# Re-staged software pipeline of the first (mean-aggregation) layer: step order on Vector, Scalar and Tensor engines, transposes split from gather sums, shorter load lead

A Trainium2 kernel in raw Bass, reviewed for correctness before it was run.

## The reference

~~~python
import numpy as np
import jax
import jax.numpy as jnp
def _softmax(x, axis=-1):
    return jax.nn.softmax(x, axis=axis)
def _gelu(x):
    return jax.nn.gelu(x, approximate=True)
def _silu(x):
    return jax.nn.silu(x)
def _sigmoid(x):
    return jax.nn.sigmoid(x)
def _layernorm(x, axis=-1, eps=1e-05):
    m = jnp.mean(x, axis=axis, keepdims=True)
    v = jnp.var(x, axis=axis, keepdims=True)
    return (x - m) / jnp.sqrt(v + eps)
def _scatter_add(tgt, idx, src, axis=0):
    return tgt.at[idx].add(src)
def _segment_sum(src, seg, n):
    return jax.ops.segment_sum(src, seg, n)
kernel_name = 'mk_gnn_resnorm_d4_gnn_r64_590b6a'
def setup_inputs(seed: int=0):
    np.random.seed(seed)
    _w = jnp.asarray
    def _rec_inputs():
        import jax
        import jax.numpy as jnp
        _gk = jax.random.key(seed)
        x = -0.0002117 + 1 * jax.random.normal(jax.random.fold_in(_gk, 1), (50000, 256), jnp.float32)
        src = jax.random.randint(jax.random.fold_in(_gk, 2), (25000,), 0, 50000, jnp.int32)
        dst = jax.random.randint(jax.random.fold_in(_gk, 3), (25000,), 0, 50000, jnp.int32)
        _o = jnp.argsort(dst, stable=True)
        src = src[_o]
        dst = dst[_o]
        edge_type_16 = jax.random.randint(jax.random.fold_in(_gk, 13), (25000,), 0, 16, jnp.int32)
        edge_type_24 = jax.random.randint(jax.random.fold_in(_gk, 14), (25000,), 0, 24, jnp.int32)
        edge_weight = jax.random.uniform(jax.random.fold_in(_gk, 15), (25000,), jnp.float32, 0.0, 1)
        return (x, src, dst, edge_type_16, edge_type_24, edge_weight)
    x, src, dst, edge_type_16, edge_type_24, edge_weight = _rec_inputs()
    def _L0_gnn_setup():
        import jax, jax.numpy as jnp
        import numpy as np
        N = 100000
        E = 50000
        F = 256
        O = 256
        EPS = 1e-05
        key = jax.random.key(seed)
        k0, k1, k2, k3, k4 = jax.random.split(key, 5)
        x = jax.random.normal(k0, (N, F), dtype=jnp.float32)
        edge_row = jax.random.randint(k1, (E,), 0, N, dtype=jnp.int32)
        edge_col = jax.random.randint(k2, (E,), 0, N, dtype=jnp.int32)
        edge_weight = jax.random.uniform(k3, (E,), dtype=jnp.float32)
        bound = float(np.sqrt(6.0 / (O + 2 * F)))
        W = jax.random.uniform(k4, (O, 2 * F), minval=-bound, maxval=bound, dtype=jnp.float32)
        gamma = jnp.ones((O,), dtype=jnp.float32)
        beta = jnp.zeros((O,), dtype=jnp.float32)
        return {'x': x, 'W': W, 'gamma': gamma, 'beta': beta, 'edge_weight': edge_weight, 'edge_row': edge_row, 'edge_col': edge_col}
    _L0_gnn_all = _L0_gnn_setup()
    _L0_gnn_in = {k: v for k, v in _L0_gnn_all.items() if k in ('W', 'gamma', 'beta')}
    del _L0_gnn_all
    def _L1_gnn_setup():
        import jax, jax.numpy as jnp
        import numpy as np
        NUM_BLOCKS = 64
        def rgcn_layer(x, src, dst, edge_type, W, root, bias):
            N, d = x.shape
            xj = x[src]
            out0 = x @ root + bias
            def body(out, inputs):
                r, Wr = inputs
                mask = (edge_type == r).astype(x.dtype)
                s = jax.ops.segment_sum(xj * mask[:, None], dst, num_segments=N)
                cnt = jax.ops.segment_sum(mask, dst, num_segments=N)
                h = s / jnp.maximum(cnt, 1.0)[:, None]
                hb = h.reshape(N, NUM_BLOCKS, d // NUM_BLOCKS)
                out = out + jnp.einsum('nbi,bio->nbo', hb, Wr).reshape(N, d)
                return (out, None)
            R = W.shape[0]
            out, _ = jax.lax.scan(body, out0, (jnp.arange(R), W))
            return out
        key = jax.random.key(seed)
        ks = jax.random.split(key, 9)
        N, d, R, E = (50000, 256, 16, 12500)
        db = d // NUM_BLOCKS
        return {'node_emb': jax.random.normal(ks[0], (N, d), jnp.float32), 'edge_index': jax.random.randint(ks[1], (2, E), 0, N), 'edge_type': jax.random.randint(ks[2], (E,), 0, R), 'W1': jax.random.normal(ks[3], (R, NUM_BLOCKS, db, db), jnp.float32) * 0.1, 'root1': jax.random.normal(ks[4], (d, d), jnp.float32) * 0.05, 'bias1': jnp.zeros((d,), jnp.float32), 'W2': jax.random.normal(ks[5], (R, NUM_BLOCKS, db, db), jnp.float32) * 0.1, 'root2': jax.random.normal(ks[6], (d, d), jnp.float32) * 0.05, 'bias2': jnp.zeros((d,), jnp.float32)}
    _L1_gnn_all = _L1_gnn_setup()
    _L1_gnn_in = {k: v for k, v in _L1_gnn_all.items() if k in ('W1', 'root1', 'bias1', 'W2', 'root2', 'bias2')}
    del _L1_gnn_all
    def _L2_gnn_setup():
        import jax, jax.numpy as jnp
        import numpy as np
        N_ENT, N_REL, C, E = (100000, 24, 256, 300000)
        key = jax.random.key(seed)
        k1, k2, k3, k4, k5, k6 = jax.random.split(key, 6)
        return {'entity_emb': jax.random.normal(k1, (N_ENT, C), dtype=jnp.float32) * 0.1, 'relation_emb': jax.random.normal(k2, (N_REL, C), dtype=jnp.float32) * 0.1, 'fc_w': jax.random.normal(k3, (C, 2 * C), dtype=jnp.float32) * 0.05, 'fc_b': jax.random.normal(k4, (C,), dtype=jnp.float32) * 0.01, 'edge_index': jax.random.randint(k5, (2, E), 0, N_ENT, dtype=jnp.int32), 'edge_type': jax.random.randint(k6, (E,), 0, N_REL, dtype=jnp.int32), 'n_hops': 2}
    _L2_gnn_all = _L2_gnn_setup()
    _L2_gnn_in = {k: v for k, v in _L2_gnn_all.items() if k in ('relation_emb', 'fc_w', 'fc_b')}
    del _L2_gnn_all
    def _L3_gnn_setup():
        import jax, jax.numpy as jnp
        import numpy as np
        N_NODES = 100000
        N_EDGES = 50000
        DIM = 256
        LEAKY_SLOPE = 0.2
        EPS = 1e-12
        key = jax.random.key(seed)
        ks = jax.random.split(key, 8)
        embeddings = jax.random.normal(ks[0], (N_NODES, DIM), dtype=jnp.float32)
        edge_src = jax.random.randint(ks[1], (N_EDGES,), 0, N_NODES, dtype=jnp.int32)
        edge_dst = jax.random.randint(ks[2], (N_EDGES,), 0, N_NODES, dtype=jnp.int32)
        edge_val = jax.random.uniform(ks[3], (N_EDGES,), dtype=jnp.float32) / 32.0
        scale = 1.0 / np.sqrt(DIM)
        W1 = jax.random.normal(ks[4], (DIM, DIM), dtype=jnp.float32) * scale
        b1 = jax.random.normal(ks[5], (DIM,), dtype=jnp.float32) * 0.01
        W2 = jax.random.normal(ks[6], (DIM, DIM), dtype=jnp.float32) * scale
        b2 = jax.random.normal(ks[7], (DIM,), dtype=jnp.float32) * 0.01
        return {'embeddings': embeddings, 'edge_src': edge_src, 'edge_dst': edge_dst, 'edge_val': edge_val, 'W1': W1, 'b1': b1, 'W2': W2, 'b2': b2}
    _L3_gnn_all = _L3_gnn_setup()
    _L3_gnn_in = {k: v for k, v in _L3_gnn_all.items() if k in ('W1', 'b1', 'W2', 'b2')}
    del _L3_gnn_all
    return {'x': x, 'src': src, 'dst': dst, 'edge_type_16': edge_type_16, 'edge_type_24': edge_type_24, 'edge_weight': edge_weight, 'L0_gnn_W': _L0_gnn_in['W'], 'L0_gnn_gamma': _L0_gnn_in['gamma'], 'L0_gnn_beta': _L0_gnn_in['beta'], 'L1_gnn_W1': _L1_gnn_in['W1'], 'L1_gnn_root1': _L1_gnn_in['root1'], 'L1_gnn_bias1': _L1_gnn_in['bias1'], 'L1_gnn_W2': _L1_gnn_in['W2'], 'L1_gnn_root2': _L1_gnn_in['root2'], 'L1_gnn_bias2': _L1_gnn_in['bias2'], 'L2_gnn_relation_emb': _L2_gnn_in['relation_emb'], 'L2_gnn_fc_w': _L2_gnn_in['fc_w'], 'L2_gnn_fc_b': _L2_gnn_in['fc_b'], 'L3_gnn_W1': _L3_gnn_in['W1'], 'L3_gnn_b1': _L3_gnn_in['b1'], 'L3_gnn_W2': _L3_gnn_in['W2'], 'L3_gnn_b2': _L3_gnn_in['b2']}
def reference(x, src, dst, edge_type_16, edge_type_24, edge_weight, L0_gnn_W, L0_gnn_gamma, L0_gnn_beta, L1_gnn_W1, L1_gnn_root1, L1_gnn_bias1, L1_gnn_W2, L1_gnn_root2, L1_gnn_bias2, L2_gnn_relation_emb, L2_gnn_fc_w, L2_gnn_fc_b, L3_gnn_W1, L3_gnn_b1, L3_gnn_W2, L3_gnn_b2):
    import jax
    import jax.numpy as jnp
    def _L0_gnn_ref(x, W, gamma, beta, edge_weight, edge_row, edge_col):
        import jax, jax.numpy as jnp
        import numpy as np
        N = 100000
        E = 50000
        F = 256
        O = 256
        EPS = 1e-05
        agg = jax.ops.segment_sum(edge_weight[:, None] * x[edge_col], edge_row, num_segments=x.shape[0])
        support = jnp.concatenate([agg, x], axis=1)
        out = support @ W.T
        mu = jnp.mean(out, axis=-1, keepdims=True)
        var = jnp.mean(jnp.square(out - mu), axis=-1, keepdims=True)
        out = (out - mu) * jax.lax.rsqrt(var + EPS) * gamma + beta
        return jax.nn.relu(out)
    def _L1_gnn_ref(node_emb, edge_index, edge_type, W1, root1, bias1, W2, root2, bias2):
        import jax, jax.numpy as jnp
        import numpy as np
        NUM_BLOCKS = 64
        def rgcn_layer(x, src, dst, edge_type, W, root, bias):
            N, d = x.shape
            xj = x[src]
            out0 = x @ root + bias
            def body(out, inputs):
                r, Wr = inputs
                mask = (edge_type == r).astype(x.dtype)
                s = jax.ops.segment_sum(xj * mask[:, None], dst, num_segments=N)
                cnt = jax.ops.segment_sum(mask, dst, num_segments=N)
                h = s / jnp.maximum(cnt, 1.0)[:, None]
                hb = h.reshape(N, NUM_BLOCKS, d // NUM_BLOCKS)
                out = out + jnp.einsum('nbi,bio->nbo', hb, Wr).reshape(N, d)
                return (out, None)
            R = W.shape[0]
            out, _ = jax.lax.scan(body, out0, (jnp.arange(R), W))
            return out
        src, dst = (edge_index[0], edge_index[1])
        x = jax.nn.relu(rgcn_layer(node_emb, src, dst, edge_type, W1, root1, bias1))
        x = rgcn_layer(x, src, dst, edge_type, W2, root2, bias2)
        return x
    def _L2_gnn_ref(entity_emb, relation_emb, fc_w, fc_b, edge_index, edge_type, n_hops):
        import jax, jax.numpy as jnp
        import numpy as np
        N_ENT, N_REL, C, E = (100000, 24, 256, 300000)
        N = entity_emb.shape[0]
        head, tail = (edge_index[0], edge_index[1])
        rel_e = relation_emb[edge_type]
        def agg(x):
            a_input = jnp.concatenate([x[head], x[tail]], axis=-1)
            e = jnp.sum((a_input @ fc_w.T + fc_b) * rel_e, axis=-1)
            e = jnp.where(e > 0, e, 0.2 * e)
            m = jax.ops.segment_max(e, head, num_segments=N)
            ex = jnp.exp(e - jax.lax.stop_gradient(m)[head])
            denom = jax.ops.segment_sum(ex, head, num_segments=N)
            w = ex / denom[head]
            agg_emb = jax.ops.segment_sum(x[tail] * w[:, None], head, num_segments=N)
            return agg_emb + x
        x = entity_emb
        res = entity_emb
        for _ in range(n_hops):
            x = agg(x)
            norm = jnp.maximum(jnp.linalg.norm(x, axis=-1, keepdims=True), 1e-12)
            x = x / norm
            res = res + x
        return x
    def _L3_gnn_ref(embeddings, edge_src, edge_dst, edge_val, W1, b1, W2, b2):
        import jax, jax.numpy as jnp
        import numpy as np
        N_NODES = 100000
        N_EDGES = 50000
        DIM = 256
        LEAKY_SLOPE = 0.2
        EPS = 1e-12
        ego_emb = embeddings @ W1.T + b1
        messages = edge_val[:, None] * embeddings[edge_src]
        neighbor_emb = jax.ops.segment_sum(messages, edge_dst, num_segments=embeddings.shape[0])
        interaction_emb = neighbor_emb * embeddings
        side_emb = (neighbor_emb + interaction_emb) @ W2.T + b2
        out = ego_emb + side_emb
        out = jnp.where(out >= 0, out, LEAKY_SLOPE * out)
        norm = jnp.sqrt(jnp.sum(out * out, axis=1, keepdims=True))
        return out / jnp.maximum(norm, EPS)
    edge_index = jnp.stack([src, dst])
    x = _layernorm(x + _L0_gnn_ref(x, L0_gnn_W, L0_gnn_gamma, L0_gnn_beta, edge_weight, src, dst), axis=-1)
    x = _layernorm(x + _L1_gnn_ref(x, edge_index, edge_type_16, L1_gnn_W1, L1_gnn_root1, L1_gnn_bias1, L1_gnn_W2, L1_gnn_root2, L1_gnn_bias2), axis=-1)
    x = _layernorm(x + _L2_gnn_ref(x, L2_gnn_relation_emb, L2_gnn_fc_w, L2_gnn_fc_b, edge_index, edge_type_24, 2), axis=-1)
    x = _layernorm(x + _L3_gnn_ref(x, src, dst, edge_weight, L3_gnn_W1, L3_gnn_b1, L3_gnn_W2, L3_gnn_b2), axis=-1)
    return x
_drawn_inputs = setup_inputs
def setup_inputs(seed=0):
    import zlib
    import numpy as np
    out = dict(_drawn_inputs(seed))
    spreads = {'L0_gnn_gamma': (1.0, 0.2),
     'L0_gnn_beta': (0.0, 0.1),
     'L1_gnn_bias1': (0.0, 0.1),
     'L1_gnn_bias2': (0.0, 0.1)}
    factors = {'L2_gnn_relation_emb': 200.0,
     'L2_gnn_fc_w': 200.0,
     'L2_gnn_fc_b': 200.0,
     'L3_gnn_b1': 64.0,
     'L3_gnn_b2': 64.0,
     'L3_gnn_W2': 2.97}
    for name, (base, spread) in spreads.items():
        noise = np.random.default_rng([zlib.crc32(name.encode()), seed]).standard_normal(out[name].shape)
        drawn = base * np.exp(spread * noise) if base else spread * noise
        out[name] = jnp.asarray(drawn.astype(out[name].dtype))
    for name, factor in factors.items():
        out[name] = (out[name] * factor).astype(out[name].dtype)
    return out
~~~

## The kernel before

This version passed the check below.

Parts that the change does not touch are left out, as marked.

~~~python
from contextlib import ExitStack
import numpy as np
import concourse.bass as bass
from concourse import mybir
F32 = mybir.dt.float32
BF16 = mybir.dt.bfloat16
F16 = mybir.dt.float16
I32 = mybir.dt.int32
ALU = mybir.AluOpType
ACT = mybir.ActivationFunctionType
AX = mybir.AxisListType
P = 128
N_NODES, D, N_EDGES = 50000, 256, 25000
TILES = -(-N_NODES // P)
ROWS = TILES * P
RING = 8
ALL_ROWS = ROWS + RING * P
PAIRS = RING // 2
EP, EC = 125, 200
MAX_ITEMS = TILES + N_EDGES // P
ITEM_CHUNKS = -(-(MAX_ITEMS + 3 * RING) // P)
ITEMS = ITEM_CHUNKS * P
R1, R2 = 16, 24
GROUP = 32
K3 = 3 * GROUP
EPS = 1e-5
FAR = 1 << 20
assert EP * EC == N_EDGES and max(R1, R2) < GROUP
OTHER, NODE, KIND, WEIGHT = range(4)
LOAD, STORE, LAST = range(3)
# ... lines 31 to 42 left out
class Phase:
# ... lines 44 to 48 left out
    def sem(self, name):
        s = self.ctx.enter_context(self.nc.semaphore(f"{self.name}_{name}"))
        self.sems.append(s)
        return s
    def pool_dma_sem(self, name):
        return self.nc.alloc_semaphore(f"{self.name}_{name}")
    def sb(self, name, shape, dt):
        return self.ctx.enter_context(self.nc.sbuf_tensor(f"{self.name}_{name}", shape, dt))
    def ps(self, name, shape, dt=F32):
        return self.ctx.enter_context(self.nc.psum_tensor(f"{self.name}_ps_{name}", shape, dt))
# ... lines 59 to 66 left out
def load_groups(eng, graph):
    return eng.value_load(graph.groups[0:1, 0:1], min_val=1, max_val=-(-MAX_ITEMS // RING))
def move_tiles(sp, graph, s, tiles, source, result, target, residual=None, lead=0):
    load_regs, store_regs = ([sp.alloc_register(f"{s['name']}_{n}{k}") for k in range(RING)] for n in ("load", "store"))
    def rows_of(regs, field, first_item):
# ... lines 72 to 82 left out
    for slot in range(RING):
        sp.dma_start(target[ROWS + slot * P:ROWS + (slot + 1) * P, :], result[:, slot, :]).then_inc(s["stored"][slot], 16)
    rows = rows_of(load_regs, LOAD, 0)
    for k in range(RING):
# ... lines 87 to 91 left out
    with sp.Fori(0, groups) as g:
        rows, next_rows = rows_of(store_regs, STORE, g * RING), rows_of(load_regs, LOAD, (g + 1) * RING + lead)
        for k in range(RING):
# ... lines 95 to 97 left out
            sp.wait_ge(s["out_ready"], item + 1)
            sp.dma_start(target[bass.ds(rows[k], P), :], result[:, k, :]).then_inc(s["stored"][k], 16)
            if not lead:
                load(next_rows[k], k, item + 1)
    for slot in range(RING):
        sp.wait_ge(s["stored"][slot], (groups + 1) * 16)
        sp.sem_inc(s["passed"], 1)
        for sem in (s["in_x"][slot],) if residual is None else (s["in_x"][slot], s["in_res"][slot]):
            sp.wait_ge(sem, (groups + 1 + (slot < lead)) * 16)
            sp.sem_inc(s["passed"], 1)
def gather_rows(pool, graph, s, index, gathered, source, extra=0):
# ... lines 109 to 138 left out
    for slot in range(RING):
        pool.wait_ge(s["in_g"][slot], (groups + 1 + (slot < extra)) * 16)
        pool.sem_inc(s["passed"], 1)
def ring_sems(ph, x_done, g_done="g_done", residual=False):
    s = {k: ph.sem(k) for k in ("zeroed", "out_ready", "passed", "g_zeroed", "index_copied")}
    s["in_x"] = [ph.sem(f"in_x{k}") for k in range(RING)]
# ... lines 145 to 207 left out
def sort_edges(nc, c, arrays, graphs, item_records):
    src, dst, kind16, kind24, weight = arrays
    HALF = RING // 2
# ... lines 211 to 375 left out
def make_items(nc, c, graphs, item_records, item_rows):
    with Phase(nc, "items") as ph:
# ... lines 378 to 387 left out
        KEEP = 3
        with nc.Block() as block:
# ... lines 390 to 419 left out
            def _(sp):
                for o in range(2):
                    sp.dma_start(graphs[o].meta[:], item_records[o].rearrange("(p i) f -> p i f", p=P)).then_inc(s_in, 16)
                sp.wait_ge(s_tab, 1)
                with nc.allow_non_contiguous_dma(reason="small tables turned once"):
                    for o in range(2):
                        rows_i, rows_f = item_rows[o]
# ... lines 427 to 442 left out
class Pair:
    def __init__(self, group, n):
# ... lines 445 to 448 left out
        self.both = slice(self.slot, self.slot + 2)
    def each(self):
        return [(self.item + q, self.slot + q) for q in range(2)]
    def wait(self, eng, sem):
        eng.wait_ge(sem, self.number + 1)
    def wait_items(self, eng, sem):
        eng.wait_ge(sem, self.item + 2)
def run_pairs(eng, graph, steps):
    groups = load_groups(eng, graph)
    for n in range(-max(ahead for _, ahead in steps), 0):
# ... lines 459 to 462 left out
        for n in range(PAIRS):
            for step, ahead in steps:
                step(Pair(g, n + ahead))
class Norm:
    def __init__(self, ph, name, eps):
        self.sum, self.minus_mean, self.squares, self.sd, self.scale, self.bias = (
            ph.sb(f"{name}_{k}", [P, RING], F32) for k in ("sum", "minus_mean", "squares", "sd", "scale", "bias"))
        self.junk = ph.sb(f"{name}_junk", [P, 2, D], F32)
        self.centred, self.squared, self.rooted, self.scaled, self.shifted = (
            ph.sem(f"{name}_{k}") for k in ("centred", "squared", "rooted", "scaled", "shifted"))
        self.eps = eps
    def centre(self, dve, pair):
        dve.tensor_scalar(self.minus_mean[:, pair.both], self.sum[:, pair.both], -1.0 / D, None, ALU.mult)\
            .then_inc(self.centred, 1)
    def spread(self, act, pair, values):
        pair.wait(act, self.centred)
        for _, k in pair.each():
            act.activation(self.junk[:, k % 2, :], values[:, k, :], ACT.Square, bias=self.minus_mean[:, k:k + 1],
                           accum_out=self.squares[:, k:k + 1]).then_inc(self.squared, 1)
        pair.wait_items(act, self.squared)
        act.activation(self.sd[:, pair.both], self.squares[:, pair.both], ACT.Sqrt, scale=1.0 / D, bias=self.eps[:])\
            .then_inc(self.rooted, 1)
    def invert(self, dve, pair):
        pair.wait(dve, self.rooted)
        dve.reciprocal(self.scale[:, pair.both], self.sd[:, pair.both]).then_inc(self.scaled, 1)
    def shift(self, dve, pair):
        pair.wait(dve, self.scaled)
        dve.tensor_tensor(self.bias[:, pair.both], self.minus_mean[:, pair.both], self.scale[:, pair.both], ALU.mult)\
            .then_inc(self.shifted, 1)
    def apply(self, act, s, pair, result, values):
        pass_wait(act, s, self.shifted, pair.number + 1)
        for _, k in pair.each():
            act.wait_ge(s["stored"][k], (pair.lap + 1) * 16)
            act.activation(result[:, k, :], values[:, k, :], ACT.Identity, scale=self.scale[:, k:k + 1],
                           bias=self.bias[:, k:k + 1]).then_inc(s["out_ready"], 1)
def mean_layer(nc, c, graph, w, gamma, beta, eps, x_in, x_out):
    with Phase(nc, "l0") as ph:
        x, gathered, agg_t, x_t, products, scaled, shifted, summed, result = (
            ph.sb(k, [P, RING, D], F32) for k in ("x", "gathered", "agg_t", "x_t", "products", "scaled", "shifted",
                                                  "summed", "result"))
        index = ph.sb("index", [P, RING, 1], I32)
        hot = ph.sb("hot", [P, RING, P], F32)
        ps_a = [ph.ps(f"a{k}", [P, 2 * D])[:, 0:D] for k in range(2)]
        ps_x = [ph.ps(f"x{k}", [P, 2 * D])[:, 0:D] for k in range(2)]
        ps_b = [ph.ps(f"b{k}", [P, 2 * D])[:, 0:D] for k in range(4)]
        s = ring_sems(ph, "summed")
        for k in ("g_done", "made", "a_done", "acc", "xt", "b_done", "products", "scaled", "shifted", "summed"):
            s[k] = ph.sem(k)
        inner, outer = Norm(ph, "inner", eps), Norm(ph, "outer", eps)
        with nc.Block() as block:
            @block.sync
            def _(sp):
                move_tiles(sp, graph, s, x, x_in, result, x_out, lead=4)
            @block.gpsimd
            def _(pool):
                gather_rows(pool, graph, s, index, gathered, x_in, extra=2)
            @block.vector
            def _(dve):
                def make(pair):
                    for j, k in pair.each():
                        one_hot(dve, c, graph, hot[:, k, :], j, graph.meta[:, bass.ds(j, 1), WEIGHT], s["made"])
                def accumulate(pair):
                    for j, k in pair.each():
                        pass_wait(dve, s, s["a_done"], j + 1)
                        dve.wait_ge(s["acc"], j + 1)
                        dve.scalar_tensor_tensor(agg_t[:, k, :], agg_t[:, (k - 1) % RING, :],
                                                 graph.keep[:, bass.ds(j, 1)], ps_a[k % 2], ALU.mult, ALU.add)\
                            .then_inc(s["acc"], 1)
                        one_hot(dve, c, graph, hot[:, (k + 2) % RING, :], j + 2, graph.meta[:, bass.ds(j + 2, 1), WEIGHT],
                                s["made"])
                def centre_inner(pair):
                    pair.wait_items(dve, s["products"])
                    inner.centre(dve, pair)
                def combine(pair):
                    for j, k in pair.each():
                        dve.scalar_tensor_tensor(scaled[:, k, :], products[:, k, :], inner.minus_mean[:, k:k + 1],
                                                 gamma[:], ALU.add, ALU.mult).then_inc(s["scaled"], 1)
                    pair.wait(dve, inner.scaled)
                    for j, k in pair.each():
                        dve.wait_ge(s["scaled"], j + 1)
                        dve.scalar_tensor_tensor(shifted[:, k, :], scaled[:, k, :], inner.scale[:, k:k + 1], beta[:],
                                                 ALU.mult, ALU.add).then_inc(s["shifted"], 1)
                    for j, k in pair.each():
                        dve.wait_ge(s["shifted"], j + 1)
                        dve.scalar_tensor_tensor(summed[:, k, :], shifted[:, k, :], 0.0, x[:, k, :], ALU.max, ALU.add,
                                                 accum_out=outer.sum[:, k:k + 1]).then_inc(s["summed"], 1)
                def centre_outer(pair):
                    pair.wait_items(dve, s["summed"])
                    outer.centre(dve, pair)
                dve.memset(agg_t[:], 0.0).then_inc(s["zeroed"], 1)
                dve.memset(result[:], 0.0).then_inc(s["zeroed"], 1)
                dve.wait_ge(s["zeroed"], 2)
                dve.sem_inc(s["acc"], 1)
                make(Pair(0, 0))
                run_pairs(dve, graph, ((lambda p: outer.invert(dve, p), 0), (centre_outer, 1),
                                       (lambda p: inner.invert(dve, p), 2), (lambda p: outer.shift(dve, p), 0),
                                       (centre_inner, 3), (accumulate, 5), (combine, 2)))
            @block.scalar
            def _(act):
                def evacuate(pair):
                    for j, k in pair.each():
                        act.wait_ge(s["a_done"], j + 1)
                        act.copy(x_t[:, k, :], ps_x[k % 2]).then_inc(s["xt"], 1)
                def take(pair):
                    for j, k in pair.each():
                        act.wait_ge(s["b_done"], j + 1)
                        act.activation(products[:, k, :], ps_b[k % 4], ACT.Identity, accum_out=inner.sum[:, k:k + 1])\
                            .then_inc(s["products"], 1)
                run_pairs(act, graph, ((lambda p: outer.spread(act, p, summed), 1),
                                       (lambda p: inner.spread(act, p, products), 3),
                                       (lambda p: outer.apply(act, s, p, result, summed), 0), (take, 4), (evacuate, 5)))
            @block.tensor
            def _(pe):
                def gather_sum(pair):
                    for j, k in pair.each():
                        pe.wait_ge(s["in_g"][k], (pair.lap + 1) * 16)
                        pe.wait_ge(s["made"], j + 1)
                        for f in range(2):
                            last = pe.matmul(ps_a[k % 2][:, f * P:(f + 1) * P], gathered[:, k, f * P:(f + 1) * P],
                                             hot[:, k, :], start=True, stop=True)
                        last.then_inc(s["g_done"], 1)
                        pe.wait_ge(s["in_x"][k], (pair.lap + 1) * 16)
                        for f in range(2):
                            last = pe.transpose(ps_x[k % 2][:, f * P:(f + 1) * P], x[:, k, f * P:(f + 1) * P], c.ident[:])
                        last.then_inc(s["a_done"], 1)
                def product(pair):
                    for j, k in pair.each():
                        pe.wait_ge(s["acc"], j + 2)
                        pe.wait_ge(s["xt"], j + 1)
                        for i in range(4):
                            left = agg_t if i < 2 else x_t
                            last = pe.matmul(ps_b[k % 4], left[:, k, i % 2 * P:(i % 2 + 1) * P], w[:, i, :],
                                             start=(i == 0), stop=(i == 3))
                        last.then_inc(s["b_done"], 1)
                run_pairs(pe, graph, ((product, 4), (gather_sum, 5)))
class OldNorm:
    def __init__(self, ph, s, name):
        self.stats = ph.sb(f"{name}_stats", [P, 2, 6], F32)
        self.mv = ph.sb(f"{name}_mv", [P, 2, 2], F32)
        self.sd = ph.sb(f"{name}_sd", [P, 2], F32)
        self.rs = ph.sb(f"{name}_rs", [P, 2], F32)
        self.st, self.ag, self.dev, self.inv = (ph.sem(f"{name}_{k}") for k in ("st", "ag", "dev", "inv"))
    def moments(self, dve, s, values, j, p):
        dve.bn_stats(self.stats[:, p, :], values).then_inc(self.st, 1)
        pass_wait(dve, s, self.st, j + 1)
        dve.bn_aggr(self.mv[:, p, :], self.stats[:, p, :]).then_inc(self.ag, 1)
    def deviation(self, act, eps, j, p):
        act.wait_ge(self.ag, j + 1)
        act.activation(self.sd[:, p:p + 1], self.mv[:, p, 1:2], ACT.Sqrt, bias=eps[:]).then_inc(self.dev, 1)
    def inverse(self, dve, j, p):
        dve.wait_ge(self.dev, j + 1)
        dve.reciprocal(self.rs[:, p:p + 1], self.sd[:, p:p + 1]).then_inc(self.inv, 1)
    def apply(self, dve, out, values, p):
        return dve.tensor_scalar(out, values, self.mv[:, p, 0:1], self.rs[:, p:p + 1], ALU.subtract, ALU.mult)
def count_edges(nc, c, graph, node_rows):
    HALF = RING // 2
    with Phase(nc, "count") as ph:
        hot = ph.sb("hot", [P, RING, P], BF16)
        kind = ph.sb("kind", [P, RING, R1], BF16)
        window = ph.sb("window", [P, R1, ITEMS], F32)
        total = ph.sb("total", [P, R1, ITEMS], F32)
        names = ph.sb("names", [P, ITEM_CHUNKS, P], F16)
        row = ph.sb("row", [P, 2, RING, P], F16)
        hot_t = ph.sb("hot_t", [P, 2, RING, P], F32)
        kind2 = ph.sb("kind2", [P, 2, RING, R1], F32)
        own = ph.sb("own", [P, 2, RING, R1], F32)
        ps_c = [ph.ps(f"c{h}", [P, 2 * D])[:, 0:HALF * R1] for h in range(2)]
        ps_n = ph.ps("n", [P, 2 * D])[:, 0:P]
        ps_e = [ph.ps(f"e{h}", [P, 2 * D])[:, 0:RING * R1] for h in range(2)]
        s = {k: ph.sem(k) for k in ("made", "counted", "taken", "zeroed", "passed", "turned", "named", "named_out",
                                    "summed", "hot_t", "kind2", "looked", "own", "shared", "chain", "last")}
        row_in = [ph.sem(f"row{h}") for h in range(2)]
        with nc.Block() as block:
            @block.sync
            def _(sp):
                sp.wait_ge(s["named"], ITEM_CHUNKS)
                sp.dma_start(node_rows.rearrange("(q p) n -> p q n", p=P), names[:]).then_inc(s["named_out"], 16)
                sp.wait_ge(s["named_out"], 16)
                groups = load_groups(sp, graph)
                for h in range(2):
# ... lines 643 to 654 left out
            def _(dve):
# ... lines 656 to 658 left out
                def make(item, half):
                    for q in range(HALF):
                        dve.tensor_scalar(hot[:, half * HALF + q, :], c.iota16[:, 0:P],
                                          graph.meta[:, bass.ds(item + q, 1), NODE], None, ALU.is_equal)
                    kinds(kind[:, half * HALF:(half + 1) * HALF, :], item, HALF).then_inc(s["made"], 1)
                dve.memset(window[:], 0.0).then_inc(s["zeroed"], 1)
                dve.memset(graph.share[:], 1.0).then_inc(s["chain"], 1)
# ... lines 666 to 675 left out
                for r in range(R1):
                    last = dve.tensor_tensor_scan(total[:, r, :], graph.keep[:], window[:, r, :], 0.0, ALU.mult, ALU.add)
                last.then_inc(s["summed"], 1)
                def look(j, g, h, lap):
                    dve.wait_ge(row_in[h], (lap + 1) * 16)
                    dve.sem_inc(s["passed"], 1)
                    dve.tensor_scalar(hot_t[:, h], row[:, h], c.item_id[:, 0:1], None, ALU.is_equal).then_inc(s["hot_t"], 1)
                    kinds(kind2[:, h], j, RING).then_inc(s["kind2"], 1)
                def take(j, g, h):
                    dve.wait_ge(s["looked"], g + 1)
                    dve.tensor_tensor(own[:, h], kind2[:, h], ps_e[h].rearrange("p (k r) -> p k r", r=R1), ALU.mult)\
# ... lines 687 to 691 left out
                with dve.Fori(0, (groups + 1) // 2) as pair:
                    for h in range(2):
                        g = pair * 2 + h
                        look((g + 1) * RING, g + 1, 1 - h, pair + h)
                        take(g * RING, g, h)
                        dve.wait_ge(s["kind2"], g + 2)
                dve.drain().then_inc(s["last"], 1)
# ... lines 699 to 703 left out
            def _(act):
                for q in range(ITEM_CHUNKS):
                    act.wait_ge(s["turned"], q + 1)
                    act.copy(names[:, q, :], ps_n).then_inc(s["named"], 1)
                groups = load_groups(act, graph)
# ... lines 709 to 716 left out
            def _(pe):
                for q in range(ITEM_CHUNKS):
                    if q:
                        pe.wait_ge(s["named"], q)
                    pe.transpose(ps_n, graph.meta[:, q * P:(q + 1) * P, NODE], c.ident[:]).then_inc(s["turned"], 1)
                groups = load_groups(pe, graph)
                with pe.Fori(0, groups) as g:
                    for half in range(2):
                        pe.wait_ge(s["made"], g * 2 + half + 1)
                        pe.wait_ge(s["taken"], g * 2 + half + 1)
                        for q in range(HALF):
# ... lines 728 to 731 left out
                regs = [pe.alloc_register(f"last{k}") for k in range(RING)]
                pe.wait_ge(s["summed"], 1)
                with pe.Fori(0, (groups + 1) // 2) as pair:
                    for h in range(2):
# ... lines 736 to 742 left out
                        last.then_inc(s["looked"], 1)
def relation_layer(nc, c, graph, name, root, table, bias, eps, x_in, x_out, residual=None):
    with Phase(nc, name) as ph:
        x = ph.sb("x", [P, RING, D], F32)
# ... lines 747 to 757 left out
        biased = ph.sb("biased", [P, 4, D], F32)
        summed = ph.sb("summed", [P, 2, D], F32)
        result = ph.sb("result", [P, RING, D], F32)
        ps_x = [ph.ps(f"x{k}", [P, 2 * D])[:, 0:D] for k in range(2)]
        ps_k = ph.ps("k", [P, 4 * D], BF16)
        ps_w = ph.ps("w", [P, 4 * D])
        ps_b = [ph.ps(f"b{k}", [P, 2 * D])[:, 0:D] for k in range(2)]
        s = ring_sems(ph, "a_done", "multiplied", residual is not None)
        for k in ("made_kind", "made_hot", "a_done", "xt", "kt", "w_done", "multiplied", "message", "b_done", "total",
                  "biased"):
            s[k] = ph.sem(k)
        norm = OldNorm(ph, s, "norm") if residual is not None else None
        with nc.Block() as block:
            @block.sync
            def _(sp):
                move_tiles(sp, graph, s, x, x_in, result, x_out, None if residual is None else (res, residual))
            @block.gpsimd
            def _(pool):
                gather_rows(pool, graph, s, index, gathered, x_in)
            @block.vector
            def _(dve):
# ... lines 779 to 794 left out
                def finish(j, k, lap):
                    p = k % 2
                    dve.wait_ge(s["b_done"], j + 1)
                    dve.scalar_tensor_tensor(total[:, p, :], total[:, 1 - p, :], graph.keep[:, bass.ds(j, 1)],
                                             ps_b[p], ALU.mult, ALU.add).then_inc(s["total"], 1)
# ... lines 800 to 802 left out
                    if residual is not None:
                        dve.wait_ge(s["in_res"][k], (lap + 1) * 16)
                        dve.wait_ge(s["biased"], j + 1)
                        dve.tensor_tensor(summed[:, p, :], biased[:, k % 4, :], res[:, k, :], ALU.add)\
                            .then_inc(s["res_done"], 1)
                        dve.wait_ge(s["res_done"], j + 1)
                        norm.moments(dve, s, summed[:, p, :], j, p)
                def normalise(j, k, lap):
                    norm.inverse(dve, j, k % 2)
                    dve.wait_ge(s["stored"][k], (lap + 1) * 16)
                    dve.wait_ge(norm.inv, j + 1)
                    norm.apply(dve, result[:, k, :], summed[:, k % 2, :], k % 2).then_inc(s["out_ready"], 1)
                dve.memset(total[:], 0.0).then_inc(s["zeroed"], 1)
                dve.memset(result[:], 0.0).then_inc(s["zeroed"], 1)
                dve.wait_ge(s["zeroed"], 2)
                groups = load_groups(dve, graph)
# ... lines 819 to 833 left out
            def _(act):
                def evacuate(j, k, lap):
                    act.wait_ge(s["a_done"], j + 1)
                    act.copy(kind_t[:, k % 2, :], ps_k[0:K3, 0:P]).then_inc(s["kt"], 1)
                    act.activation(x_t[:, k % 2, :], ps_x[k % 2], ACT.Copy, scale=first[:, k:k + 1])\
                        .then_inc(s["xt"], 1)
                groups = load_groups(act, graph)
                evacuate(*at(0, 0))
                evacuate(*at(0, 1))
                evacuate(*at(0, 2))
                if residual is not None:
                    norm.deviation(act, eps, 0, 0)
                with act.Fori(0, groups) as g:
                    for k in range(RING):
                        j = g * RING + k
                        evacuate(*at(g, k + 3))
                        if residual is not None:
                            norm.deviation(act, eps, j + 1, (k + 1) % 2)
                        else:
                            act.wait_ge(s["stored"][k], (g + 1) * 16)
                            act.wait_ge(s["biased"], j + 1)
                            act.activation(result[:, k, :], biased[:, k % 4, :], ACT.Relu).then_inc(s["out_ready"], 1)
            @block.tensor
            def _(pe):
                def turn(j, k, lap):
                    pe.wait_ge(s["made_kind"], j + 1)
                    pe.transpose(ps_k[0:K3, 0:P], kind[:, k, :], c.ident_b[:])
                    pe.wait_ge(s["in_x"][k], (lap + 1) * 16)
                    for f in range(2):
                        last = pe.transpose(ps_x[k % 2][:, f * P:(f + 1) * P], x[:, k, f * P:(f + 1) * P], c.ident[:])
                    last.then_inc(s["a_done"], 1)
                def blocks(j, k, lap):
                    pe.wait_ge(s["kt"], j + 1)
# ... lines 867 to 871 left out
                    last.then_inc(s["w_done"], 1)
                def products(j, k, lap):
                    pe.wait_ge(s["made_hot"], j + 1)
                    pe.wait_ge(s["xt"], j + 1)
                    for f in range(2):
                        pe.matmul(ps_b[k % 2], x_t[:, k % 2, f * P:(f + 1) * P], root[:, f, :], start=(f == 0), stop=False)
                    pe.wait_ge(s["message"], j + 1)
                    for i in range(2):
                        last = pe.matmul(ps_b[k % 2], hot[:, k % 2, :], message[:, k % 2, i, :], start=False, stop=(i == 1))
                    last.then_inc(s["b_done"], 1)
                groups = load_groups(pe, graph)
                turn(*at(0, 0))
                blocks(*at(0, 0))
                turn(*at(0, 1))
# ... lines 886 to 893 left out
def at_plus(j, k, lap, more):
    return j + more, (k + more) % RING, lap + (k + more) // RING
def interaction_layer(nc, c, graph, w1, w2, bias, eps, x_in, x_out):
    with Phase(nc, "l3") as ph:
        x = ph.sb("x", [P, RING, D], F32)
# ... lines 899 to 918 left out
        with nc.Block() as block:
# ... lines 920 to 926 left out
            def _(dve):
                def make(j, k, lap):
                    one_hot(dve, c, graph, hot[:, k % 2, :], j, graph.meta[:, bass.ds(j, 1), WEIGHT], s["made"])
                def accumulate(j, k, lap):
                    p = k % 2
                    dve.wait_ge(s["a_done"], j + 1)
                    dve.scalar_tensor_tensor(agg_t[:, p, :], agg_t[:, 1 - p, :], graph.keep[:, bass.ds(j, 1)], ps_a[p],
                                             ALU.mult, ALU.add).then_inc(s["acc"], 1)
                    make(*at_plus(j, k, lap, 2))
                    dve.wait_ge(s["xt"], j + 1)
                    dve.wait_ge(s["acc"], j + 1)
                    dve.scalar_tensor_tensor(mix_t[:, p, :], x_t[:, p, :], 1.0, agg_t[:, p, :], ALU.add, ALU.mult)\
                        .then_inc(s["mix"], 1)
                def activate(j, k, lap):
                    p = k % 2
                    dve.wait_ge(s["b_done"], j + 1)
                    dve.tensor_tensor(biased[:, p, :], ps_b[p], bias[:], ALU.add).then_inc(s["biased"], 1)
                    dve.wait_ge(s["biased"], j + 1)
                    dve.scalar_tensor_tensor(leaky[:, p, :], biased[:, p, :], 0.2, biased[:, p, :], ALU.mult, ALU.max)\
                        .then_inc(s["leaky"], 1)
                def add(j, k, lap):
# ... lines 948 to 954 left out
                    dve.scalar_tensor_tensor(summed[:, p, :], leaky[:, p, :], length[:, 2, p:p + 1], x[:, k, :],
                                             ALU.mult, ALU.add).then_inc(s["summed"], 1)
                    dve.wait_ge(s["summed"], j + 1)
                    norm.moments(dve, s, summed[:, p, :], j, p)
                def normalise(j, k, lap):
                    norm.inverse(dve, j, k % 2)
                    dve.wait_ge(s["stored"][k], (lap + 1) * 16)
                    dve.wait_ge(norm.inv, j + 1)
                    norm.apply(dve, result[:, k, :], summed[:, k % 2, :], k % 2).then_inc(s["out_ready"], 1)
                dve.memset(agg_t[:], 0.0).then_inc(s["zeroed"], 1)
                dve.memset(result[:], 0.0).then_inc(s["zeroed"], 1)
                dve.wait_ge(s["zeroed"], 2)
                groups = load_groups(dve, graph)
# ... lines 968 to 982 left out
            def _(act):
                def evacuate(j, k, lap):
                    act.wait_ge(s["a_done"], j + 1)
                    act.copy(x_t[:, k % 2, :], ps_x[k % 2]).then_inc(s["xt"], 1)
                def measure(j, k, lap):
                    p = k % 2
# ... lines 989 to 1006 left out
            def _(pe):
                def gather_sum(j, k, lap):
                    pe.wait_ge(s["in_g"][k], (lap + 1) * 16)
                    pe.wait_ge(s["made"], j + 1)
                    for f in range(2):
                        last = pe.matmul(ps_a[k % 2][:, f * P:(f + 1) * P], gathered[:, k, f * P:(f + 1) * P],
                                         hot[:, k % 2, :], start=True, stop=True)
                    last.then_inc(s["g_done"], 1)
                    pe.wait_ge(s["in_x"][k], (lap + 1) * 16)
                    for f in range(2):
                        last = pe.transpose(ps_x[k % 2][:, f * P:(f + 1) * P], x[:, k, f * P:(f + 1) * P], c.ident[:])
                    last.then_inc(s["a_done"], 1)
                def product(j, k, lap):
                    pe.wait_ge(s["acc"], j + 1)
                    pe.wait_ge(s["xt"], j + 1)
                    for i in range(2):
                        pe.matmul(ps_b[k % 2], x_t[:, k % 2, i * P:(i + 1) * P], w1[:, i, :], start=(i == 0), stop=False)
                    pe.wait_ge(s["mix"], j + 1)
                    for i in range(2):
                        last = pe.matmul(ps_b[k % 2], mix_t[:, k % 2, i * P:(i + 1) * P], w2[:, i, :], start=False,
                                         stop=(i == 1))
                    last.then_inc(s["b_done"], 1)
                groups = load_groups(pe, graph)
                gather_sum(*at(0, 0))
# ... lines 1031 to 1038 left out
MASK = -1e30
FLOOR = -1e29
TINY = 1e-24
LN_SCALE = 16
class InverseRoot:
    def __init__(self, ph, name):
# ... lines 1045 to 1050 left out
        self.have_v, self.logged, self.first, self.s_a, self.s_b, self.done = (
            ph.sem(f"{name}_{k}") for k in ("have_v", "logged", "first", "s_a", "s_b", "done"))
    def guess(self, act, shift, j, p):
        act.wait_ge(self.have_v, j + 1)
        act.activation(self.log[:, p:p + 1], self.v[:, p:p + 1], ACT.Ln, scale=float(2 ** LN_SCALE)).then_inc(self.logged, 1)
# ... lines 1056 to 1058 left out
    def refine(self, dve, j, p):
# ... lines 1060 to 1065 left out
        dve.tensor_tensor(self.root[:, q], self.b[:, q], y, ALU.mult).then_inc(self.done, 1)
def attention_hop(nc, c, graph, name, head_w, tail_w, shift, x_in, x_out, residual=None):
    last_hop = residual is not None
    with Phase(nc, name) as ph:
# ... lines 1070 to 1113 left out
        with nc.Block() as block:
# ... lines 1115 to 1121 left out
            def _(dve):
                def make(j, k, lap):
                    dve.tensor_scalar(kind[:, k, :], c.iota[:, 0:GROUP], graph.meta[:, bass.ds(j, 1), KIND], None,
                                      ALU.is_equal)
                    dve.tensor_scalar(mask[:, k, :], c.iota[:, 0:P], graph.meta[:, bass.ds(j, 1), NODE], MASK,
                                      ALU.not_equal, ALU.mult).then_inc(s["made"], 1)
                def score(j, k, lap):
                    p = k % 2
# ... lines 1130 to 1135 left out
                def maximum(j, k, lap):
# ... lines 1137 to 1150 left out
                    dve.scalar_tensor_tensor(minus_max[:, q], small[:, 1, q], -1.0, old, ALU.mult, ALU.min)\
                        .then_inc(s["mm"], 1)
                def combine(j, k, lap):
                    p = k % 2
                    q = slice(p, p + 1)
# ... lines 1156 to 1206 left out
                dve.tensor_scalar(restart[:], graph.keep[:], FLOOR, -FLOOR, ALU.mult, ALU.add).then_inc(s["zeroed"], 1)
                dve.memset(result[:], 0.0).then_inc(s["zeroed"], 1)
                dve.wait_ge(s["zeroed"], 2)
                groups = load_groups(dve, graph)
# ... lines 1211 to 1227 left out
            def _(act):
# ... lines 1229 to 1231 left out
                def heads(j, k, lap):
                    act.wait_ge(s["hw_done"], j + 1)
                    act.copy(head_t[0:R2, k % 2, :], ps_h[0:R2, 0:P]).then_inc(s["ht"], 1)
                def evacuate(j, k, lap):
                    act.wait_ge(s["turned"], j + 1)
                    act.copy(x_t[:, k % 2, :], ps_x[:, 0:D]).then_inc(s["xt"], 1)
                    act.copy(kind_t[:, k % 2, :], ps_k[0:GROUP, 0:P]).then_inc(s["kt"], 1)
                def exponentials(j, k, lap):
# ... lines 1240 to 1244 left out
                def measure(j, k, lap):
# ... lines 1246 to 1248 left out
                    inv.guess(act, shift, j, k % 2)
                def outer(j, k, lap):
                    inv2.guess(act, shift, j, k % 2)
                steps = [(leak, 4), (heads, 5), (evacuate, 6), (exponentials, 4), (measure, 2)]
# ... lines 1253 to 1265 left out
            def _(pe):
                def turn(j, k, lap):
                    pe.wait_ge(s["made"], j + 1)
                    pe.transpose(ps_k[0:GROUP, 0:P], kind[:, k, :], c.ident[:])
                    pe.wait_ge(s["in_x"][k], (lap + 1) * 16)
                    for f in range(2):
                        last = pe.transpose(ps_x[:, f * P:(f + 1) * P], x[:, k, f * P:(f + 1) * P], c.ident[:])
                    last.then_inc(s["turned"], 1)
                def project(j, k, lap):
                    p = k % 2
                    pe.wait_ge(s["kt"], j + 1)
                    pe.wait_ge(s["in_g"][k], (lap + 1) * 16)
                    pe.matmul(ps_w[:, 0:D + 1], kind_t[0:R2, p, :], tail_w[0:R2, :], start=True, stop=True)
                    pe.wait_ge(s["xt"], j + 1)
                    for f in range(2):
                        last = pe.matmul(ps_h[0:R2, 0:P], head_w[:, f, 0:R2], x_t[:, p, f * P:(f + 1) * P],
# ... lines 1282 to 1395 left out
def build(nc, a, out):
    def dram(name, shape, dt=F32):
        return nc.dram_tensor(name, shape, dt).ap()
    with ExitStack() as ctx:
        def sb(name, shape, dt):
            return ctx.enter_context(nc.sbuf_tensor(name, shape, dt))
# ... lines 1402 to 1408 left out
        with ExitStack() as prep:
            def sb_prep(name, shape, dt):
                return prep.enter_context(nc.sbuf_tensor(name, shape, dt))
# ... lines 1412 to 1435 left out
def kernel(**inputs):
# ... lines 1437 to 1440 left out
    aps = {k[3:]: nc.dram_tensor(k, v.shape, mybir.dt.from_np(v.dtype), kind="ExternalInput").ap()
           for k, v in arrays.items()}
    out = nc.dram_tensor("out", (ALL_ROWS, D), F32, kind="ExternalOutput").ap()
# ... lines 1444 to 1447 left out
~~~

## The change

The change shortens the pipeline of `mean_layer` so that each pair of items spends fewer trips between product and store, and reorders the steps so that an engine meets its ready work first. The x transposes leave `gather_sum` for a step of their own, `turn`, one trip later, with a semaphore `turned`. `a_done` now marks the gather matmuls alone and also frees the gathered rows. Because `combine` runs one pair ahead instead of two, the x loads lead by 2 items instead of 4.

~~~diff
--- before.py
+++ after.py
@@ -504,16 +504,16 @@
         hot = ph.sb("hot", [P, RING, P], F32)
         ps_a = [ph.ps(f"a{k}", [P, 2 * D])[:, 0:D] for k in range(2)]
         ps_x = [ph.ps(f"x{k}", [P, 2 * D])[:, 0:D] for k in range(2)]
         ps_b = [ph.ps(f"b{k}", [P, 2 * D])[:, 0:D] for k in range(4)]
-        s = ring_sems(ph, "summed")
-        for k in ("g_done", "made", "a_done", "acc", "xt", "b_done", "products", "scaled", "shifted", "summed"):
+        s = ring_sems(ph, "summed", "a_done")
+        for k in ("turned", "made", "a_done", "acc", "xt", "b_done", "products", "scaled", "shifted", "summed"):
             s[k] = ph.sem(k)
         inner, outer = Norm(ph, "inner", eps), Norm(ph, "outer", eps)
         with nc.Block() as block:
             @block.sync
             def _(sp):
-                move_tiles(sp, graph, s, x, x_in, result, x_out, lead=4)
+                move_tiles(sp, graph, s, x, x_in, result, x_out, lead=2)
             @block.gpsimd
             def _(pool):
                 gather_rows(pool, graph, s, index, gathered, x_in, extra=2)
             @block.vector
@@ -553,25 +553,25 @@
                 dve.memset(result[:], 0.0).then_inc(s["zeroed"], 1)
                 dve.wait_ge(s["zeroed"], 2)
                 dve.sem_inc(s["acc"], 1)
                 make(Pair(0, 0))
-                run_pairs(dve, graph, ((lambda p: outer.invert(dve, p), 0), (centre_outer, 1),
-                                       (lambda p: inner.invert(dve, p), 2), (lambda p: outer.shift(dve, p), 0),
-                                       (centre_inner, 3), (accumulate, 5), (combine, 2)))
+                run_pairs(dve, graph, ((lambda p: inner.invert(dve, p), 1), (centre_inner, 2), (combine, 1),
+                                       (lambda p: outer.invert(dve, p), 0), (lambda p: outer.shift(dve, p), 0),
+                                       (accumulate, 5), (centre_outer, 1)))
             @block.scalar
             def _(act):
                 def evacuate(pair):
                     for j, k in pair.each():
-                        act.wait_ge(s["a_done"], j + 1)
+                        act.wait_ge(s["turned"], j + 1)
                         act.copy(x_t[:, k, :], ps_x[k % 2]).then_inc(s["xt"], 1)
                 def take(pair):
                     for j, k in pair.each():
                         act.wait_ge(s["b_done"], j + 1)
                         act.activation(products[:, k, :], ps_b[k % 4], ACT.Identity, accum_out=inner.sum[:, k:k + 1])\
                             .then_inc(s["products"], 1)
-                run_pairs(act, graph, ((lambda p: outer.spread(act, p, summed), 1),
-                                       (lambda p: inner.spread(act, p, products), 3),
-                                       (lambda p: outer.apply(act, s, p, result, summed), 0), (take, 4), (evacuate, 5)))
+                run_pairs(act, graph, ((lambda p: outer.spread(act, p, summed), 0),
+                                       (lambda p: inner.spread(act, p, products), 2), (evacuate, 4), (take, 3),
+                                       (lambda p: outer.apply(act, s, p, result, summed), 0)))
             @block.tensor
             def _(pe):
                 def gather_sum(pair):
                     for j, k in pair.each():
@@ -579,13 +579,15 @@
                         pe.wait_ge(s["made"], j + 1)
                         for f in range(2):
                             last = pe.matmul(ps_a[k % 2][:, f * P:(f + 1) * P], gathered[:, k, f * P:(f + 1) * P],
                                              hot[:, k, :], start=True, stop=True)
-                        last.then_inc(s["g_done"], 1)
+                        last.then_inc(s["a_done"], 1)
+                def turn(pair):
+                    for j, k in pair.each():
                         pe.wait_ge(s["in_x"][k], (pair.lap + 1) * 16)
                         for f in range(2):
                             last = pe.transpose(ps_x[k % 2][:, f * P:(f + 1) * P], x[:, k, f * P:(f + 1) * P], c.ident[:])
-                        last.then_inc(s["a_done"], 1)
+                        last.then_inc(s["turned"], 1)
                 def product(pair):
                     for j, k in pair.each():
                         pe.wait_ge(s["acc"], j + 2)
                         pe.wait_ge(s["xt"], j + 1)
@@ -593,9 +595,9 @@
                             left = agg_t if i < 2 else x_t
                             last = pe.matmul(ps_b[k % 4], left[:, k, i % 2 * P:(i % 2 + 1) * P], w[:, i, :],
                                              start=(i == 0), stop=(i == 3))
                         last.then_inc(s["b_done"], 1)
-                run_pairs(pe, graph, ((product, 4), (gather_sum, 5)))
+                run_pairs(pe, graph, ((product, 3), (turn, 4), (gather_sum, 5)))
 class OldNorm:
     def __init__(self, ph, s, name):
         self.stats = ph.sb(f"{name}_stats", [P, 2, 6], F32)
         self.mv = ph.sb(f"{name}_mv", [P, 2, 2], F32)
~~~

## The check

The check is the build for the chip, then a run in the instruction-level simulator with its race detector on. The run must end, and the outputs must be finite and agree with the reference within bounds. The ways it can end:

A. it passes
B. a data race: two accesses to the same memory (SBUF, PSUM or DRAM) that nothing orders, a PSUM bank conflict among them
C. a semaphore race: a wait that different increments can meet, or an increment or clear that is not ordered with a wait and can change what the wait sees
D. deadlock or hang: instructions wait on each other for ever, whether the build finds the cycle, the simulator stops, or the run times out
E. NaN or inf turns up in an output or on the way
F. wrong values: finite, but they differ from the reference by more than the check allows
G. a read of memory that was never written or still holds another tile's data, or an access out of bounds
H. the build refuses the kernel: no space, an operand or instruction that the hardware rules do not allow, or a check of the builder such as low-precision accumulation
I. the chip stops the program with an error

## The review, before the run

Notation: trip n, pair p.
- PE runs product(n+3), turn(n+4), gather_sum(n+5).
- ACT runs outer.spread(n), inner.spread(n+2), evacuate(n+4), take(n+3), apply(n).
- DVE runs inner.invert(n+1), centre_inner(n+2), combine(n+1), outer.invert(n), outer.shift(n), accumulate(n+5), centre_outer(n+1).

**PSUM, all 8 banks used (2+2+4).** The Trainium skill's PSUM page makes any two engines on one bank and quadrant a collision, so each reuse needs an order.
- `ps_x`, two banks: turn(p) overwrites what evacuate(p-1) read. product(p-1) comes just before it on PE and waits `xt` for both items. Safe, also in the prologue (product(0), then turn(1)).
- `ps_b`, four banks: product(p) overwrites what take(p-2) read. It waits `xt` of evacuate(p) in ACT trip p-4, and take(p-2) ran in trip p-5. inner.spread(p-2), ahead of that evacuate, also waits `centred`, which needs `products`. One pair less slack than before, but ordered.
- `ps_a`, two banks: this is the least trusted place. product(p-1)'s `acc` wait no longer precedes gather_sum(p); only product(p-2) does. The order now rests on `pe.wait_ge(s["made"], j + 1)`. The one-hot for item j is issued on DVE right after the `scalar_tensor_tensor` that read `ps_a` for j-2. This needs a later DVE increment to cover earlier DVE instructions. The checked version already relies on that: in `count_edges.make`, several `hot` writes are covered by the increment on `kinds`. Safe on that basis.

**SBUF rings of 8 items (4 pairs).**
- `agg_t`: accumulate(p) waits `a_done`(p), and product(p-2) precedes it on PE. The old reader, product(p-4), is done.
- `x_t`: evacuate(p) waits `turned`(p), issued after product(p-1). Safe.
- `products`: take(p) follows inner.spread(p-1), which waits centre_inner(p-1), which is after combine(p-3). Safe.
- `summed` and outer `scale`/`bias`: combine(p+4) waits inner.rooted(p+4) from ACT trip p+2, after apply(p). outer.invert(p+4) waits for outer.spread(p+4), also after apply(p). Safe.
- combine reads `minus_mean` with no wait of its own, but inner.invert(p) has just waited `rooted`, which follows `centred`. outer.shift is covered the same way, and its `scaled` wait remains.
- `hot`: the slot for j+2 was last read by j-6, and `a_done` ≥ j+1 covers that.
- `gathered`: its only reader is the matmul that now increments `a_done`, with the same count as the old `g_done`.

**x loads and lead.** The visible end waits and `rows_of(..., (g + 1) * RING + lead)` imply RING + lead prologue loads, then 8 per group.
- The last load waits for `summed` = 8·groups + 2. combine reaches pair 4·groups, giving 8·groups + 2 increments, so lead=2 fits exactly. lead=4 would wait for ever.
- turn reaches item 8·groups + 7 and loads reach 8·groups + 9.
- The next load into a slot follows `summed`, hence the earlier `in_x` wait, so two loads never share a semaphore in flight.
- gather_sum still reaches 8·groups + 9, so `extra=2` holds.

**Deadlock.**
- turn(n+4) on PE needs x loads that follow combine(n) (DVE trip n-1) and the first store of pair n-1 (ACT trip n-1).
- That ACT trip needs turn(n+3), product(n+2) and outer.shift(n-1), all of trip n-1.
- product(n+3) needs evacuate(n+3) of trip n-1. gather_sum(n+5) needs `made` from accumulate(n+4) of trip n-1.
- Within a trip, outer.spread(n) needs centre_outer(n) of trip n-1, and outer.invert(n) follows it. take(n+3) after evacuate(n+4) is harmless, since PE issues both producers without waiting for that take.
- Prologue: turn(0..3) uses only the first 8 loads. Items 8 and 9 need combine(0), DVE trip -1, with no store. No cycle.

**Counts and numerics.** `turned` and `a_done` each rise once per item, and waits are j+1. The arithmetic, shapes and first writes are unchanged. Semaphore count is equal: `turned` replaces `g_done`.

The remaining doubt is the omitted helper lines and the detector's view of `ps_a`.

A 88%, B 5%, C 2%, D 3%, E 0.3%, F 0.7%, G 0.5%, H 0.4%, I 0.1%.
Forecast: A

## The result

The version passed the check.

## An earlier try

An earlier version of this change failed with a data race:

~~~text
PsumBankConflict: PSUM bank conflict (core 0): PE WRITE(l0_ps_x0) and the earlier Activation READ(l0_ps_x0) both use PSUM bank 2, partitions 0-31, and nothing orders them: the earlier instruction is Activation instruction #154 and engine PE is only synchronized with Activation instructions through #153. Two engines may not access one 2048-byte PSUM bank within the same 32-partition quadrant at the same time, reads included and whether or not their bytes overlap (here partitions 0-127 on Activation and 0-127 on PE): the bank is one single-ported RAM per partition and the hardware does not arbitrate. On trn2 the NEFF runs to completion and NRT reports TRAINIUM_NC_ERROR_TYPE_PSUM_COLLISION (NRT_EXEC_COMPLETED_WITH_ERR, code 1004), a colliding read can return corrupted data and a colliding Activation or DVE write is mostly dropped; measured for every pairing of a PE write, an Activation read or write and a DVE read or write in one block, clean across quadrants and across banks. Order the two with a semaphore wait, or put them on different banks. (neuron-cc's scheduler fences such pairs, in a pass concourse does not run; Tile serializes the accesses to each PSUM bank.)
[cut]
~~~

From that version to this one:

~~~diff
--- before.py
+++ after.py
@@ -590,19 +590,19 @@
                 def product(pair):
                     for j, k in pair.each():
                         pe.wait_ge(s["acc"], j + 2)
                         pe.wait_ge(s["xt"], j + 1)
                         for i in range(4):
                             left = agg_t if i < 2 else x_t
                             last = pe.matmul(ps_b[k % 4], left[:, k, i % 2 * P:(i % 2 + 1) * P], w[:, i, :],
                                              start=(i == 0), stop=(i == 3))
                         last.then_inc(s["b_done"], 1)
-                run_pairs(pe, graph, ((turn, 4), (product, 3), (gather_sum, 5)))
+                run_pairs(pe, graph, ((product, 3), (turn, 4), (gather_sum, 5)))
 class OldNorm:
     def __init__(self, ph, s, name):
         self.stats = ph.sb(f"{name}_stats", [P, 2, 6], F32)
         self.mv = ph.sb(f"{name}_mv", [P, 2, 2], F32)
         self.sd = ph.sb(f"{name}_sd", [P, 2], F32)
         self.rs = ph.sb(f"{name}_rs", [P, 2], F32)
         self.st, self.ag, self.dev, self.inv = (ph.sem(f"{name}_{k}") for k in ("st", "ag", "dev", "inv"))
     def moments(self, dve, s, values, j, p):
         dve.bn_stats(self.stats[:, p, :], values).then_inc(self.st, 1)
~~~

## Which parts matter

Each of these was run through the same check:

- the change without its part at lines 557 to 564 (from `run_pairs(dve, graph, ((lambda p: outer.invert(dve, p), 0), (centre_ou`) of the kernel before: read memory that it had not written, or went out of bounds ("RuntimeError: Attempt to read data for psum tensor l0_ps_x0 (id: 14) accessed memory that's potentially conflicting with /   - sort_ps_rank0 (line 58, ")

## Why

**`ps_x`, two banks, decided by the earlier try.** `turn` writes `ps_x[k % 2]` and `evacuate` reads it, so each pair uses both banks and turn(p) overwrites what evacuate(p-1) read. The passing order is `run_pairs(pe, graph, ((product, 3), (turn, 4), (gather_sum, 5)))`. In one trip PE issues product(p-1) and then turn(p). product(p-1) has waited `pe.wait_ge(s["xt"], j + 1)` for both items of p-1, so both copies out of `ps_x` have finished.

The earlier try had turn before product. turn(p) then started when the newest `xt` wait on PE belonged to product(p-2) of the previous trip, and nothing held it behind evacuate(p-1). The tool reported exactly this pair: "PE WRITE(l0_ps_x0) and the earlier Activation READ(l0_ps_x0)". The diff between the two versions is that single line, so it settles the cause. The trip in which it was caught is not shown.

**The `turned` semaphore.** `a_done` now marks only the gather matmuls, and `turned` marks the transposes. `evacuate` must therefore wait `act.wait_ge(s["turned"], j + 1)`.

The run without lines 557 to 564 put back the old Vector order and, by the hunk's line numbers, also the old wait on `a_done` at line 564. It failed with a read of `l0_ps_x0` that still conflicted with `sort_ps_rank0`. The prologue explains this: gather_sum(0) runs at n = -5 and turn(0) at n = -4, so `a_done` can reach 1 before any transpose has written the bank. That run removes two edits together. Its message fits the wait; what the old Vector order alone would do is not run.

**`ps_a`, two banks.** Before the change, gather_sum(p) followed product(p-1), whose `acc` wait covered the Vector read. Now only product(p-2) comes before it. The remaining order is `pe.wait_ge(s["made"], j + 1)`: in `accumulate`, the `one_hot` for j + 2 is issued after the `scalar_tensor_tensor` that read the bank for j. The pass shows that the detector accepts this order. The tool text above also speaks of an engine being synchronised "through" an instruction number, which suits that reading. Moving that `one_hot` ahead of the bank read would remove the order (not run).

**`ps_b`, four banks.** product(p) overwrites what take(p-2) read. evacuate(p) runs on Scalar in trip p-4 and take(p-2) in trip p-5, so the `xt` wait covers that take. With `evacuate` now before `take` in the trip, the margin is exactly enough. Running `evacuate` one pair further ahead would lose it (not run).

**Load lead.** `combine` at offset 1 ends at pair 4·groups, so `summed` ends at 8·groups + 2. The visible end waits give RING + lead + 8·groups loads. If each load waits for the previous user of its slot, the last one needs 8·groups + lead, so `lead=2` fits exactly. Keeping `lead=4` would then leave the sync engine waiting for ever (not run). The load lines are left out above, so this rests on the visible waits and the pass.

**Gathered rows.** `a_done` rises after the same matmuls as the old `g_done`, once per item, so the release of gathered slots keeps its counts.

The evidence does not settle whether each reordered step was necessary, nor how much margin the passing order has elsewhere.

## On a chip

The `ps_a` order rests on a Vector increment covering the Vector PSUM read issued just before it, with no wait between the two in the lines shown (the body of `one_hot` is left out). The Trainium skill's VectorE page says that a next instruction which is not held may start before the earlier one has finished, and that the pipeline drain is no data-visibility fence, so the simulator's pass leaves that order unproved on a chip. No chip run is shown.

## The review in hindsight

The forecast was right. The deciding step was the `ps_x` line: "product(p-1) comes just before it on PE and waits `xt` for both items. Safe, also in the prologue". That is the very order whose absence made the earlier try fail, and it was read off the `run_pairs` tuple and the `xt` wait without any run. The `ps_b` arithmetic also holds with the code shown, and the load-lead arithmetic holds if each load waits for the previous user of its slot.

The review gave least trust to `ps_a`. Both failing runs touched `ps_x`, but in the version under review `ps_a` is still the order with the least explicit wait, so that doubt was fair.

One point is thin. On the split of `a_done` and `turned` the review names the right wait, "evacuate(p) waits `turned`(p)", but does not say why it is needed. Its count line, "`turned` and `a_done` each rise once per item, and waits are j+1", does not tell the two semaphores apart. The old wait would have had matching counts too, and the run that put it back, together with the old Vector order, failed on a read of `l0_ps_x0`. The reason to state is that `a_done` no longer follows the transposes, so `evacuate` has to wait on the semaphore raised by the last transpose into the bank it reads.

## What to carry to other kernels

When steps of a software pipeline change places within a trip, list for each PSUM bank the wait that the writing engine has already passed when it overwrites. Swapping two steps on one engine can remove that wait while every count stays equal. When one step is split in two, follow each old semaphore to its waiters and check that each still waits on the instruction that produces what it reads. Recheck the first trips of the prologue, where the split steps start in different trips.
